# A change to a kernel

A Trainium2 kernel in raw Bass. Each change is traced through the code before it is run; then its result is given, and at the end why.

## The inputs

From the reference program:

~~~python
kernel_name = 'mk_lm_tower_d2_tok_ids512_r4_80dea3'
~~~

The reference program's inputs, by name, type and shape:

~~~text
x: int32 [1, 2048]
L0_tok_weights: float32 [64, 128]
L0_attn_Wq: float32 [128, 128]
L0_attn_bq: float32 [128]
L0_attn_Wk: float32 [128, 128]
L0_attn_bk: float32 [128]
L0_attn_Wv: float32 [128, 128]
L0_attn_bv: float32 [128]
L0_attn_Wo: float32 [128, 128]
L0_attn_bo: float32 [128]
L0_attn_gamma: float32 [128]
L0_attn_beta: float32 [128]
L0_ffn_w_gate: float32 [64, 128]
L0_ffn_w1: float32 [64, 64, 128]
L0_ffn_w2: float32 [64, 64, 128]
L0_ffn_w3: float32 [64, 64, 128]
L0_ffn_w_sg: float32 [256, 128]
L0_ffn_w_su: float32 [256, 128]
L0_ffn_w_sd: float32 [128, 256]
L1_attn_ln_w: float32 [128]
L1_attn_ln_b: float32 [128]
L1_attn_in_proj_w: float32 [1536, 128]
L1_attn_conv_w: float32 [768, 3]
L1_attn_conv_b: float32 [768]
L1_attn_x_proj_w: float32 [24, 768]
L1_attn_dt_head_w: float32 [768, 8]
L1_attn_dt_head_b: float32 [768]
L1_attn_D_param: float32 [768]
L1_attn_reduce_w: float32 [128, 768]
L1_attn_wq: float32 [128, 128]
L1_attn_wk: float32 [128, 128]
L1_attn_wv: float32 [128, 128]
L1_attn_W1: float32 [8, 16, 16]
L1_attn_b1: float32 [8, 1, 16]
L1_attn_ttt_norm_w: float32 [8, 16]
L1_attn_ttt_norm_b: float32 [8, 16]
L1_attn_lr_w: float32 [8, 1, 128]
L1_attn_lr_b: float32 [8]
L1_attn_token_idx_delta: float32 [8]
L1_attn_post_norm_w: float32 [128]
L1_attn_post_norm_b: float32 [128]
L1_attn_qnet_w: float32 [128, 128]
L1_attn_gain_q_w: float32 [128, 128]
L1_attn_gain_k_w: float32 [128, 128]
L1_ffn_W_q: float32 [128, 1024]
L1_ffn_keys: float32 [8, 64, 2, 64]
L1_ffn_down_embed: float32 [16384, 128]
L1_ffn_up_embed: float32 [16384, 128]
~~~

## The kernel

This version passes the check below. Parts that the changes do not touch are left out, as marked.

~~~python
from contextlib import ExitStack
import numpy as np
import concourse.bass as bass
from concourse import mybir
F32 = mybir.dt.float32
BF16 = mybir.dt.bfloat16
I32 = mybir.dt.int32
ACT = mybir.ActivationFunctionType
ALU = mybir.AluOpType
AX_X = mybir.AxisListType.X
T = 2048
D = 128
VOCAB = 64
# ... lines 14 to 29 left out
    def sb(self, name, shape, dt=F32):
        return self.stack.enter_context(self.nc.sbuf_tensor(f"{self.tag}_{name}", shape, dt))
    def ps(self, name, shape, dt=F32):
        return self.stack.enter_context(self.nc.psum_tensor(f"{self.tag}_{name}_ps", shape, dt))
    def sem(self, name):
        self.sems.append(self.flags.enter_context(self.nc.semaphore(f"{self.tag}_{name}")))
        return self.sems[-1]
def clear_ended(engine):
    for scope in Scope.ended:
        for sem in scope.sems:
# ... lines 40 to 64 left out
def layer_norm(nc, tag, src, dst, ones_over_d, eps, gamma=None, beta=None, add_to=None):
    HALF = CH // 2
    with Scope(nc, tag) as s:
        centred = s.sb("centred", [D, NCH, CH])
        squared = s.sb("squared", [D, NCH, CH])
        std, rstd = s.sb("std", [D, CH]), s.sb("rstd", [D, CH])
        eps_col = s.sb("eps", [D, 1])
        spread = s.sb("spread", [D, NCH, D])
        mean_ps = s.ps("mean", [D, NCH, CH])
        var_ps = s.ps("var", [D, CH])
# ... lines 75 to 79 left out
        half = lambda k: slice(k * HALF, (k + 1) * HALF)
        pair = lambda k: slice(2 * k, 2 * k + 2)
# ... lines 82 to 147 left out
U = VOCAB
NP = CH
HEADS = 8
DH = D // HEADS
HT = T // HEADS
SPLIT = 6 * DH
MAXROWS = SPLIT + 2 * HEADS
ABSENT = -1e30
def norm_columns(nc, tag, src, dst, n, ones_over_d, eps, gamma=None, beta=None, add_to=None):
    with Scope(nc, tag) as s:
        centred, squared, std, rstd = (s.sb(x, [D, n]) for x in ("centred", "squared", "std", "rstd"))
        eps_col = s.sb("eps", [D, 1])
        mean_ps, var_ps = s.ps("mean", [D, CH]), s.ps("var", [D, CH])
        S = {x: s.sem(x) for x in "eps_set mean_ready centred_ready squared_ready var_ready std_ready rstd_ready scaled done".split()}
        with nc.Block() as block:
            @block.gpsimd
            def _(pool):
                clear_ended(pool)
                pool.memset(eps_col[:], eps).then_inc(S["eps_set"], 1)
            @block.tensor
            def _(pe):
                nc.tensor.matmul(mean_ps[:, 0:n], ones_over_d[:], src, start=True, stop=True).then_inc(S["mean_ready"], 1)
                pe.wait_ge(S["squared_ready"], 1)
                nc.tensor.matmul(var_ps[:, 0:n], ones_over_d[:], squared[:], start=True, stop=True).then_inc(S["var_ready"], 1)
            @block.scalar
            def _(act):
                act.wait_ge(S["centred_ready"], 1)
                nc.scalar.activation(squared[:], centred[:], ACT.Square).then_inc(S["squared_ready"], 1)
                act.wait_ge(S["eps_set"], 1)
                act.wait_ge(S["var_ready"], 1)
                nc.scalar.activation(std[:], var_ps[:, 0:n], ACT.Sqrt, bias=eps_col[:]).then_inc(S["std_ready"], 1)
            @block.vector
            def _(dve):
                dve.wait_ge(S["mean_ready"], 1)
                nc.vector.tensor_tensor(centred[:], src, mean_ps[:, 0:n], ALU.subtract).then_inc(S["centred_ready"], 1)
                dve.wait_ge(S["std_ready"], 1)
                nc.vector.reciprocal(rstd[:], std[:]).then_inc(S["rstd_ready"], 1)
                dve.wait_ge(S["rstd_ready"], 1)
                if gamma is None:
                    nc.vector.tensor_tensor(dst, centred[:], rstd[:], ALU.mult).then_inc(S["done"], 1)
                    return
                nc.vector.scalar_tensor_tensor(out=centred[:], in0=centred[:], scalar=gamma, in1=rstd[:],
                                               op0=ALU.mult, op1=ALU.mult).then_inc(S["scaled"], 1)
                dve.wait_ge(S["scaled"], 1)
                if add_to is None:
                    nc.vector.tensor_scalar(dst, centred[:], beta, None, ALU.add).then_inc(S["done"], 1)
                else:
                    wide = lambda x: x.rearrange("p (a b) -> p a b", b=U)
                    nc.vector.scalar_tensor_tensor(out=wide(dst), in0=wide(centred[:]), scalar=beta, in1=add_to,
                                                   op0=ALU.add, op1=ALU.add).then_inc(S["done"], 1)
def embed(nc, ids, table_t, words, onehot, first, beside):
    with Scope(nc, "emb") as s:
# ... lines 200 to 202 left out
        loaded, words_loaded, vocab_set, cast, done = (s.sem(n) for n in ("loaded", "words_loaded", "vocab_set", "cast", "done"))
        with nc.Block() as block:
# ... lines 205 to 214 left out
            def _(pool):
                clear_ended(pool)
                for b in range(2):
                    pool.iota(vocab_i[b * U:(b + 1) * U, :], pattern=[[0, 1]], base=0, channel_multiplier=1).then_inc(vocab_set, 1)
            @block.vector
            def _(dve):
                dve.wait_ge(vocab_set, 2)
                nc.vector.tensor_copy(vocab_f[:], vocab_i[:]).then_inc(cast, 1)
                dve.wait_ge(cast, 1)
                dve.wait_ge(loaded, 16)
# ... lines 225 to 244 stand in the diff
        count, absent = s.sb("count", [D, HEADS]), s.sb("absent", [D, HEADS])
        absent_diag = s.sb("absent_diag", [U, HEADS, U])
        q_all = s.sb("q_all", [D, NP], BF16)
        k_all = s.sb("k_all", [D, HEADS, NP], BF16)
        t0, t1 = s.sb("t0", [D, 2, NP]), s.sb("t1", [D, 2, NP])
        part1, part2 = s.sb("part1", [D, 2, NP], BF16), s.sb("part2", [D, 2, NP], BF16)
        v_words = s.sb("v_words", [D, NB, DH])
        v_all = s.sb("v_all", [D, HEADS, NB, 4 * DH])
        word_max = s.sb("word_max", [D, NB, U])
        masked = s.sb("masked", [D, NB, HEADS, U])
        neg_max = s.sb("neg_max", [D, NB, HEADS])
        neg_parts = s.sb("neg_parts", [D, NB, HEADS, 2], BF16)
# ... lines 257 to 281 stand in the diff
                nc.gpsimd.tensor_copy(k_all[SPLIT:MAXROWS].rearrange("p h n -> p (h n)"),
                                      chooser_f[SPLIT:MAXROWS, :]).then_inc(S["chooser_ready"], 1)
            @block.tensor
            def _(pe):
                pe.wait_ge(loaded, ATT_LOADED)
                for a, w in enumerate((wk, wq)):
                    for c in range(HEADS):
                        mm = nc.tensor.matmul(proj_ps[:, a, c * U:(c + 1) * U], w[:, c * D:(c + 1) * D], xn2[:, 0:U],
# ... lines 290 to 303 left out
                for b in range(NB):
                    mm = nc.tensor.transpose(misc_ps[:].bitcast(BF16)[0:2 * HEADS, b * D:(b + 1) * D],
                                             neg_parts[:, b].rearrange("p h x -> p (h x)"), ident[:])
                mm.then_inc(S["turned"], 1)
                def scores(u):
                    pair, kb, x = u // (2 * NB), u // 2 % NB, u % 2
# ... lines 310 to 313 left out
                def values(u):
                    pair, kb, x = u // (2 * NB), u // 2 % NB, u % 2
                    pe.wait_ge(S["exp_done"], u + 1)
                    if kb == 0 and pair >= 2:
                        pe.wait_ge(S["ctx_ready"], 2 * (pair - 1))
                    nc.tensor.matmul(acc_ps[64 * x:64 * x + 64, pair % 2, :], v_all[:, 2 * pair + x, kb, :], probs[:, u % 4, :],
                                     start=(kb == 0), stop=(kb == NB - 1), skip_group_check=True).then_inc(S["pv_done"], 1)
                pe.wait_ge(S["word_max_ready"], NB)
# ... lines 322 to 329 stand in the diff
                    values(u)
                    values(u + 1)
# ... lines 332 to 342 stand in the diff
                    act.wait_ge(S["t0_ready"], a + 1)
                    nc.scalar.activation(part1[:, a, :], t0[:, a, :], ACT.Copy).then_inc(S["part1_ready"], 1)
                for a in range(2):
                    act.wait_ge(S["t1_ready"], a + 1)
                    nc.scalar.activation(part2[:, a, :], t1[:, a, :], ACT.Copy).then_inc(S["part2_ready"], 1)
# ... lines 348 to 351 left out
                nc.scalar.activation(q_all[SPLIT:MAXROWS, :], misc_ps[:].bitcast(BF16)[0:2 * HEADS, 0:NP],
                                     ACT.Copy).then_inc(S["rows_ready"], 1)
                act.wait_ge(S["absent_ready"], 1)
                for u in range(UNITS):
                    pair, x = u // (2 * NB), u % 2
                    act.wait_ge(S["st_ready"], u + 1)
                    if u >= 4:
# ... lines 359 to 364 stand in the diff
                V.reduce_sum(count[:], onehot[:].rearrange("p (h t) -> p h t", t=HT), AX_X).then_inc(S["counted"], 1)
                dve.wait_ge(S["counted"], 1)
                V.tensor_scalar(absent[:], count[:], 0.5, ABSENT, ALU.is_lt, ALU.mult).then_inc(S["absent_ready"], 1)
                dve.wait_ge(loaded, ATT_LOADED)
                dve.wait_ge(S["absent_ready"], 1)
                V.tensor_tensor(absent_diag[:], ident_f[0:U, 0:U].unsqueeze(1).broadcast_to([U, HEADS, U]),
                                absent[0:U, :].unsqueeze(2).broadcast_to([U, HEADS, U]), ALU.mult).then_inc(S["diag_ready"], 1)
# ... lines 372 to 391 left out
                    V.tensor_tensor(v_words[rows], heads(v_ps[rows, 0:D]), heads(bv[rows, :]), ALU.add).then_inc(S["v_words_ready"], 1)
# ... lines 393 to 401 left out
                V.tensor_reduce(neg_max[:].rearrange("p b h -> p (b h)"), masked[:].rearrange("p b h i -> p (b h) i"), AX_X, ALU.max,
# ... lines 403 to 405 left out
                dve.wait_ge(S["first_part"], 1)
                V.tensor_tensor(neg_parts[:, :, :, 1], neg_max[:], neg_parts[:, :, :, 0], ALU.subtract).then_inc(S["second_part"], 1)
# ... lines 408 to 429 stand in the diff
        total, nmean, var, rstd = (s.sb(x, [D, NCH]) for x in ("total", "nmean", "var", "rstd"))
        eps = s.sb("eps", [D, 1])
        turn_ps, tok_ps = s.ps("turn", [D, 2, CH]), s.ps("tok", [D, 6, CH])
        S = {n: s.sem(n) for n in ("cleared eps_set turn_ready words_ready total_ready nmean_ready centred_ready var_ready "
                                   "std_ready rstd_ready scaled_ready h_ready x_ready h_stored x_stored").split()}
        by_head = lambda ap: ap.rearrange("p (c x t) -> p c x t", x=2, t=HT)
        half = lambda ap, k: ap[:, 2 * k * D:(2 * k + 2) * D]
        pair = lambda ap, k: ap[:, 2 * k:2 * k + 2]
        wide = lambda ap, k: pair(ap, k).unsqueeze(2).broadcast_to([D, 2, D])
        by_tile = lambda ap: ap.rearrange("p (t d) -> p t d", d=D)
        cols = lambda c: slice(c * CH, (c + 1) * CH)
        bank = lambda x, c: tok_ps[:, c if x == 0 else (4 + c) % 6, :]
        with nc.Block() as block:
# ... lines 443 to 450 left out
            def _(pe):
                for k in range(2):
                    for t in range(2):
                        mm = nc.tensor.transpose(turn_ps[:, k, t * D:(t + 1) * D], src[:, (2 * k + t) * D:(2 * k + t + 1) * D],
# ... lines 455 to 461 left out
                for c in range(NCH):
                    pe.wait_ge(S["scaled_ready"], c // 2 + 1)
                    if c >= 2:
                        pe.wait_ge(S["h_stored"], c - 1)
                    nc.tensor.matmul(bank(1, c), scaled[:, c * D:(c + 1) * D], onehot[:, cols(c)], start=True,
                                     stop=True).then_inc(S["x_ready"], 1)
            @block.scalar
            def _(act):
# ... lines 470 to 478 stand in the diff
                                                 bias=nmean[:, t:t + 1], accum_out=var[:, t:t + 1])
                    x.then_inc(S["var_ready"], 1)
                    act.wait_ge(S["var_ready"], k + 1)
                    nc.scalar.activation(pair(rstd, k), pair(var, k), ACT.Sqrt, scale=(1.0 + EPS_2) / D,
                                         bias=eps[:]).then_inc(S["std_ready"], 1)
                for c in range(NCH):
                    act.wait_ge(S["x_ready"], c + 1)
                    nc.scalar.activation(xn[:, cols(c)], bank(1, c), ACT.Identity, scale=scale,
                                         bias=shift).then_inc(S["x_stored"], 1)
            @block.vector
# ... lines 489 to 494 stand in the diff
                    V.tensor_scalar(pair(nmean, k), pair(total, k), -1.0 / D, None, ALU.mult).then_inc(S["nmean_ready"], 1)
                    dve.wait_ge(S["nmean_ready"], k + 1)
                    V.tensor_tensor(by_tile(half(centred, k)), by_tile(half(words, k)), wide(nmean, k),
                                    ALU.add).then_inc(S["centred_ready"], 1)
                def scale_rows(k):
                    dve.wait_ge(S["std_ready"], k + 1)
                    V.reciprocal(pair(rstd, k), pair(rstd, k)).then_inc(S["rstd_ready"], 1)
# ... lines 502 to 504 left out
                def keep(c):
                    dve.wait_ge(S["h_ready"], c + 1)
                    V.tensor_copy(h[:, cols(c)], bank(0, c)).then_inc(S["h_stored"], 1)
# ... lines 508 to 514 left out
def lay_out_attention(inp):
# ... lines 516 to 520 left out
    masks = np.zeros((D, 4), np.float32)
# ... lines 522 to 525 left out
    chooser = np.zeros((HEADS, 2, HEADS, NP), np.float32)
    for h in range(HEADS):
        chooser[h, :, h] = 1.0
    return {
        "ids": a["x"].astype(np.int32).reshape(T),
        "table_t": np.ascontiguousarray(a["L0_tok_weights"].T),
# ... lines 532 to 540 stand in the diff
EXPERTS = 64
INTER = 64
PAIRS = EXPERTS // 2
TOP_K = 6
BIG = 3.0e38
TT = T // D
def router(nc, w_gate, row_masks, loaded, ident, xn, comb_a, comb_b):
    TT = NP // D
    with Scope(nc, "rt") as s:
# ... lines 550 to 556 left out
        total = s.sb("total", [D, TT])
# ... lines 558 to 562 left out
        S = {n: s.sem(n) for n in ("scores_ready stored top_ready cut left_ready shifted exp_ready "
                                   "chosen_ready masked total_ready inverse_ready weight_ready turned part_ready "
                                   "rest_ready a_ready rest2_ready b_ready").split()}
        wide = lambda ap: ap.broadcast_to([D, TT, EXPERTS])
        with nc.Block() as block:
# ... lines 568 to 571 left out
            def _(pe):
                pe.wait_ge(loaded, 32)
                for t in range(TT):
                    mm = nc.tensor.matmul(score_ps[:, t, :], xn[:, t * D:(t + 1) * D], w_gate[:],
# ... lines 576 to 591 left out
            def _(dve):
                dve.wait_ge(S["scores_ready"], 1)
                nc.vector.tensor_copy(score[:], score_ps[:]).then_inc(S["stored"], 1)
# ... lines 595 to 620 left out
                nc.vector.scalar_tensor_tensor(out=rest[:], in0=part[:], scalar=row_masks[:, 0:1],
                                               in1=comb_ps[:], op0=ALU.mult,
                                               op1=ALU.add).then_inc(S["rest_ready"], 1)
                dve.wait_ge(S["a_ready"], 1)
                nc.vector.tensor_tensor(rest2[:], rest[:], comb_a[:],
                                        ALU.subtract).then_inc(S["rest2_ready"], 1)
                dve.wait_ge(S["rest2_ready"], 1)
                nc.vector.tensor_scalar(comb_b[:], rest2[:], row_masks[:, 1:2], None,
                                        ALU.mult).then_inc(S["b_ready"], 1)
# ... lines 630 to 636 stand in the diff
        gate = s.sb("gate", [D, 2, NP])
        gated = s.sb("gated", [D, 2, NP])
        hidden = s.sb("hidden", [D, 2, NP])
        x1_ps, x3_ps, cb_ps = s.ps("x1", [D, 2, CH]), s.ps("x3", [D, 2, CH]), s.ps("cb", [D, 2, CH])
        out_ps = s.ps("out", [D, CH])
        S = {n: s.sem(n) for n in ("pick_ready x1_ready x3_ready cb_ready gate_ready gated_ready hidden_ready "
                                   "out_done stored").split()}
        with nc.Block() as block:
# ... lines 645 to 693 left out
            def _(dve):
                for n in range(ITEMS):
# ... lines 696 to 700 left out
                    if n < 2:
                        nc.vector.tensor_tensor(hidden[:, b, :], gate[:, b, :], x3_ps[:, b, :], ALU.mult).then_inc(S["gated_ready"], 1)
                        dve.wait_ge(S["gated_ready"], n + 1)
                        dve.sem_inc(S["hidden_ready"], 1)
                        continue
                    nc.vector.tensor_tensor(gated[:, b, :], gate[:, b, :], x3_ps[:, b, :], ALU.mult).then_inc(S["gated_ready"], 1)
                    dve.wait_ge(S["gated_ready"], n + 1)
# ... lines 708 to 714 stand in the diff
    routed = np.stack([w1.transpose(0, 2, 1), w3.transpose(0, 2, 1), w2], axis=2)
    sg, su, sd = a["L0_ffn_w_sg"], a["L0_ffn_w_su"], a["L0_ffn_w_sd"]
    shared = np.stack([np.stack([sg[i * D:(i + 1) * D].T, su[i * D:(i + 1) * D].T, sd[:, i * D:(i + 1) * D].T], 1)
                       for i in range(2)])
    packed = np.concatenate([shared, routed]).reshape((2 + PAIRS) * D, 3 * D)
    masks = np.zeros((D, 2), np.float32)
# ... lines 721 to 726 left out
PK_HEADS = 8
N_KEYS = 64
TOPK = 16
GROUPS = 2 * PK_HEADS
# ... lines 731 to 733 left out
CAND = sum(ROWS)
NSIM = GROUPS * N_KEYS
def product_key_weights(s):
    return {n: s.sb(f"pk_{n}", shape) for n, shape in dict(
        wq=[N_KEYS, GROUPS, D], keys=[N_KEYS, GROUPS, N_KEYS], up=[CAND, D], w=[D, NSIM + CAND]).items()}
def fetch_product_keys(sp, dram, k, loaded):
    flat = lambda ap: ap.rearrange("p a b -> p (a b)")
    for dst, src in ((flat(k["wq"][:]), "pk_wq"), (flat(k["keys"][:]), "pk_keys"), (k["up"][:], "pk_up"),
                     (k["w"][:, NSIM:], "pk_down")):
        sp.dma_start(dst, dram[src]).then_inc(loaded, 16)
def product_keys(nc, weights, ident, xn, h, out):
    with Scope(nc, "pk") as s:
# ... lines 746 to 749 left out
        for b in range(2):
            buf.append({n: s.sb(f"{n}{b}", shape) for n, shape in dict(
# ... lines 752 to 754 left out
                scaled=[D, PK_HEADS, CAND], quarter=[D, PK_HEADS // 2, CAND], pair=[D, PK_HEADS // 4, CAND],
# ... lines 756 to 758 left out
        out_ps = s.ps("out", [D, CH])
        S = {n: s.sem(n) for n in ("sims_ready xd_ready top_a cut_a top1_done "
                                   "cand_ready gelu_ready top_b cut_b top_c cut_c shifted exp_ready lowered others_ready masked "
                                   "total inverse scaled quartered paired wt_ready gwt_ready out_ready copied stored").split()}
        flat = lambda ap: ap.rearrange("p a b -> p (a b)")
        tile = lambda n: slice(n * D, n * D + D)
        with nc.Block() as block:
# ... lines 766 to 769 left out
                    sp.dma_start(out[tile(n), :], tokens[:, n, :]).then_inc(S["stored"], 16)
                sp.wait_ge(S["stored"], 16 * TT)
            @block.gpsimd
            def _(pool):
                clear_ended(pool)
                P = nc.gpsimd
# ... lines 776 to 815 left out
                    P.tensor_tensor(B["scaled"][:], B["masked"][:],
                                    B["inverse"][:].unsqueeze(2).broadcast_to([D, PK_HEADS, CAND]),
                                    ALU.mult).then_inc(S["scaled"], 1)
# ... lines 819 to 826 left out
                    P.tensor_tensor(B["pair"][:], B["quarter"][:, 0:PK_HEADS // 4, :], B["quarter"][:, PK_HEADS // 4:, :],
                                    ALU.add).then_inc(S["paired"], 1)
# ... lines 829 to 857 left out
                        mm = nc.tensor.matmul(wt_ps[:, 0:D], buf[n % 2]["pair"][:, g, :], ident[:], start=(g == 0),
                                              stop=(g == PK_HEADS // 4 - 1), skip_group_check=True)
# ... lines 860 to 974 left out
    wq = a["L1_ffn_W_q"].T.reshape(GROUPS, N_KEYS, D).transpose(1, 0, 2).reshape(N_KEYS, GROUPS * D)
# ... lines 976 to 979 left out
MB = 8
NMB = T // MB
RW = MB * HEADS
QUAD = 4
EXT = DH + 1
TTT_EPS = 1e-6
WIN = 5
GROUP = 3
BAND = D + 2 * WIN
# ... lines 989 to 1015 left out
        S = {x: s.sem(x) for x in (
            "norm_loaded gains_loaded lr_loaded pk_loaded projected cos_done sin_done rotated kv_done target_done "
            "ev_ready ev_stored lr_ready lr_stored eta_done eta_k_done edges sc_ready sc_masked mx_ready nmx_ready "
            "ex_ready inv_ready g_ready diag_ready out_ready stored pk_ready pk_stored consts padded prep prepared "
            "krow_ready set small_done").split()}
        cols = lambda c: slice(c * CH, (c + 1) * CH)
        order, at = [], {}
# ... lines 1023 to 1165 left out
                    mm = nc.tensor.matmul(pr[x // 8][:, x % 8 * N_KEYS:(x % 8 + 1) * N_KEYS], pk["wq"][:, x, :], pk["keys"][:, x, :],
                                          start=(x % 8 == 0), stop=(x % 8 == 7), skip_group_check=True)
# ... lines 1168 to 1296 left out
                    V.tensor_copy(gain[:, cols(c)], (pr[2], pr[3], pr[4], sc_ps)[c][:]).then_inc(S["stored"], 1)
# ... lines 1298 to 1304 left out
    for dst, src in ((k["head_cols"][:], "ttt_head_cols"), (k["head_rows"][:], "ttt_head_rows"),
                     (k["mask_ab"][:].rearrange("p a b c -> p (a b c)"), "ttt_mask_ab"),
                     (k["tok"][:, 0:MB], "ttt_inv"), (k["g"][:], "ttt_g"),
                     (k["w0"][:, 0:DH], "ttt_w0"), (k["b0"][RW:D, 0:DH], "ttt_b0")):
# ... lines 1309 to 1314 left out
        raw=[s.sb(f"raw{b}", [D, QUAD, 2, MB]) for b in range(2)],
# ... lines 1316 to 1323 left out
    for half, (src, off) in enumerate(((kT, MB), (qT, 0))):
# ... lines 1325 to 1327 left out
        P.tensor_copy(chain["raw"][b][:, :, half, :], x)
# ... lines 1329 to 1340 left out
        i_ = P.tensor_tensor(chain["up"][b][0:RW, j], kr[:, j, :].unsqueeze(1).broadcast_to([RW, HEADS, DH]),
                             constants["head_rows"][:].unsqueeze(2).broadcast_to([RW, HEADS, DH]), ALU.mult)
# ... lines 1343 to 1358 left out
        first, kq, raw, ab, up, bup, em, g2, z_part, grad = (chain[x] for x in (
            "first", "kq", "raw", "ab", "up", "bup", "em", "g2", "z_part", "grad"))
# ... lines 1361 to 1370 left out
        S = {n: s.sem(n) for n in (
            "kq_ready em_ready up_ready bup_ready gram_ready ab_ready z_ready z_stored var_done "
            "gz_done prod_done prod2_done r2_done root_done gzc_done zr_done factor_done cr_done w_done "
            "part_done grad_done state_ready zbar_ready w_stored zbar_stored").split()}
# ... lines 1375 to 1543 left out
        scaled = s.sb("scaled", [D, NCH, CH])
        var = s.sb("var", [D, NCH, CH // DH])
        eps = s.sb("eps", [D, 1])
        turn_ps = s.ps("turn", [D, NCH, CH])
# ... lines 1548 to 1660 left out
NT = 6
NS = 8
K3 = 3 * NS
XD = 96 + K3
# ... lines 1665 to 1812 left out
                def split(c):
                    cols = slice(c * CH, (c + 1) * CH)
                    dve.wait_ge(S["part1_ready"], c + 1)
                    nc.vector.scalar_tensor_tensor(out=rest[:, cols], in0=part1[:, cols], scalar=masks[:, 0:1],
                                                   in1=xd[:, cols], op0=ALU.mult, op1=ALU.add).then_inc(S["rest_ready"], 1)
# ... lines 1818 to 1846 left out
def longhorn_scan(nc, weights, loaded, ident, xn, xc, xd, xd_parts, picks, h_red, beside):
# ... lines 1848 to 1852 left out
    ST, QS = 3, 3
# ... lines 1854 to 2144 left out
def lay_out_lh(inp):
# ... lines 2146 to 2152 left out
    for j in range(3):
        for copy in range(3 if j else 1):
            at = 32 * j + NS * copy
# ... lines 2156 to 2164 left out
    masks = np.zeros((XD, 2), np.float32)
# ... lines 2166 to 2176 left out
    return {
# ... lines 2178 to 2185 left out
        "lh_spread": spread.reshape(D, NCH * XD),
        "gn_q": np.ascontiguousarray(a["L1_attn_gain_q_w"].T), "gn_k": np.ascontiguousarray(a["L1_attn_gain_k_w"].T),
        "gn_band": band, "qnet": np.ascontiguousarray(a["L1_attn_qnet_w"].T),
    }
def tower(nc, dram, out):
# ... lines 2191 to 2202 stand in the diff
            moe_w = [a.sb(f"moe_w{b}", [D, 3, D]) for b in range(WB)]
# ... lines 2204 to 2228 stand in the diff
            tp_loaded = a.sem("tp_loaded")
            constants, constants_loaded = chain_constants(a), a.sem("constants_loaded")
            def fetch_projections(sp):
                for dst, src in zip(tp_weights, ("ttt_wk", "ttt_wkp", "ttt_wq", "ttt_wqp", "ttt_wv")):
                    sp.dma_start(dst[:], dram[src]).then_inc(tp_loaded, 16)
                fetch_constants(sp, dram, constants, constants_loaded)
            with Scope(nc, "l1s") as b:
# ... lines 2236 to 2240 left out
                longhorn_inputs(nc, dram, xn, xc, xd, xd_parts, picks,
                                beside=lambda sp: fetch_longhorn(sp, dram, ls_weights, ls_loaded))
                longhorn_scan(nc, ls_weights, ls_loaded, ident, xn, xc, xd, xd_parts, picks, h_red, beside=fetch_projections)
            gain = a.sb("gain", [D, T])
            hidden = a.sb("hidden", [D, T])
            pk = product_key_weights(a)
            qnet, qnet_loaded = a.sb("qnet", [D, D]), a.sem("qnet_loaded")
            with Scope(nc, "l1t") as b:
# ... lines 2249 to 2252 left out
                raw = b.sb("raw", [D, T])
# ... lines 2254 to 2264 left out
                with Scope(nc, "gn") as e:
                    ttt_prepare(nc, dram, tp_weights, tp_loaded, constants, constants_loaded, ident, xn, kT, qT, rows, eta,
                                kv=hidden, trig=(raw, tokens[:].rearrange("p a b -> p (a b)")),
                                gn=(spare[:, 0:T], spare[:, T:2 * T + 2 * WIN]), sc=e.sb("sc", [D, TT, BAND]), gain=gain,
                                chain=chain, pk=pk, turned=turned, beside=fetch_for_finish)
# ... lines 2270 to 2276 stand in the diff
                layer_norm(nc, "ln_g", h, xn, ones_over_d, 1e-5)
                product_keys(nc, pk, ident, xn, h, out)
    clear_all(nc)
def kernel(**inputs):
# ... lines 2281 to 2287 left out
    for name, a in laid_out.items():
        arrays[f"in_{name}"] = np.ascontiguousarray(a)
        dram[name] = nc.dram_tensor(f"in_{name}", a.shape, mybir.dt.from_np(a.dtype), kind="ExternalInput").ap()
# ... lines 2291 to 2294 left out
~~~

## The check

Each version is built for the chip and then run in the instruction-level simulator with its race detector on. The run must end, and the outputs must be finite and agree with the reference within bounds. A version can fail by a data race, a semaphore race, a deadlock, NaN or inf, wrong values, a read of memory that it has not written, or a refusal by the build. The simulator fills memory that was never written with NaN and refuses most reads of bytes that still belong to an earlier tile. The race detector takes semaphore waits and drains, with what follows from them, as order. Queue order serves between TensorE's matmuls and transposes, except in the row-tile case below; on another engine it does not order a compute instruction's write after an earlier compute instruction's read, whatever the distance. It also counts as data races, when nothing orders them, two engines on one PSUM bank and 32-partition quadrant, reads included; two matmuls from different row tiles of one tiling mode into one bank and quadrant; and two Pool instructions in which different Q7 cores both read or both write the same 16 partitions, the cores being counted from each operand's start partition. A wait on an engine's compute instruction covers its earlier compute instructions. Most reads of SBUF or PSUM bytes last written under another tensor's name are refused, padding included.

## Change 1, to the kernel above

~~~diff
--- before.py
+++ after.py
@@ -225,20 +225,23 @@
                 nc.vector.tensor_scalar(onehot[:], ids_i[:], vocab_f[:, 0:1], None, ALU.is_equal).then_inc(done, 1)
 def attention_weights(s):
     return {n: s.sb(f"att_{n}", shape) for n, shape in dict(
-        wq=[D, HEADS * D], wk=[D, HEADS * D], bq=[D, HEADS], bk=[D, HEADS], wv=[D, D], bv=[D, D], wo=[DH, HEADS, D],
-        bo=[D, 1], masks=[D, 4], chooser=[MAXROWS, HEADS * NP]).items()}
-ATT_LOADED = 16 * 10
+        wq=[D, HEADS * D], wk=[D, HEADS * D], bq=[D, HEADS], bk=[D, HEADS], wv=[D, D], bv=[D, D], wo=[D, D],
+        masks=[D, 4], chooser=[MAXROWS, HEADS * NP]).items()}
+ATT_LOADED = 16 * 9
 def fetch_attention(sp, dram, k, loaded):
     for dst, src in ((k["wk"][:], "att_wk"), (k["wq"][:], "att_wq"), (k["bk"][:], "att_bk"), (k["bq"][:], "att_bq"),
                      (k["masks"][:], "att_masks"), (k["wv"][:], "att_wv"), (k["chooser"][SPLIT:], "att_chooser"),
-                     (k["wo"][:].rearrange("p a b -> p (a b)"), "att_wo"), (k["bo"][:], "att_bo")):
+                     (k["wo"][:], "att_wo")):
         sp.dma_start(dst, dram[src]).then_inc(loaded, 16)
     sp.dma_start(k["bv"][:], dram["att_bv"].partition_broadcast(D)).then_inc(loaded, 16)
-def attention0(nc, weights, loaded, ident_f, xn2, onehot, ao, beside):
+def attention0(nc, weights, loaded, ident_f, xn2, words, onehot, lines, lines_loaded, hl, xl, beside):
     NB = NP // D
     UNITS = HEADS * NB
-    wq, wk, bq, bk, wv, bv, wo, bo, masks, chooser_f = (weights[n] for n in (
-        "wq", "wk", "bq", "bk", "wv", "bv", "wo", "bo", "masks", "chooser"))
+    TILES = HEADS // 2
+    PARTS = ((0, 2), (2, 3), (3, 4))
+    wq, wk, bq, bk, wv, bv, wo, masks, chooser_f = (weights[n] for n in (
+        "wq", "wk", "bq", "bk", "wv", "bv", "wo", "masks", "chooser"))
+    bo_row, gamma_row, beta_row = (lines[:, x, :] for x in range(3))
     with Scope(nc, "att") as s:
         ident = s.sb("ident", [D, D], BF16)
         ones = s.sb("ones", [U, D])
@@ -257,25 +260,39 @@
         probs = s.sb("probs", [D, 4, NP])
         rsum = s.sb("rsum", [D, NP])
         ctx = s.sb("ctx", [DH, HEADS, NP])
+        ctx_rows = s.sb("ctx_rows", [D, NP])
+        base, added, scaled, normed, squares = (s.sb(x, [D, TILES, D]) for x in ("base", "added", "scaled", "normed", "squares"))
+        total, nmean, var, rstd = (s.sb(x, [D, 2 * TILES]) for x in ("total", "nmean", "var", "rstd"))
+        eps_col, unread = s.sb("eps", [D, 1]), s.sb("unread", [D, 1])
         st_ps = s.ps("st", [D, 4, CH])
         acc_ps = s.ps("acc", [D, 2, CH])
         v_ps, misc_ps = s.ps("v", [D, CH]), s.ps("misc", [D, CH])
         proj_ps = acc_ps
+        tile_ps = [v_ps[:, 0:D], misc_ps[:, 0:D], st_ps[:, 0, 0:D], st_ps[:, 1, 0:D]]
+        turn_ps = [st_ps[:, 2, :], st_ps[:, 3, :], acc_ps[:, 0, :]]
+        moved = [s.sem(f"moved{p}") for p in range(TILES)]
         S = {n: s.sem(n) for n in (
             "zeroed ones_set ident_ready chooser_ready counted absent_ready diag_ready absent_spread proj_ready v_ready "
             "t0_ready part1_ready t1_ready part2_ready stacked copied v_words_ready v_all_ready s_ready word_max_ready "
             "masked_ready neg_ready first_part second_part turned rows_ready st_ready exp_done pv_done rsum_ready "
-            "ctx_ready out_ready out_stored").split()}
+            "ctx_ready base_turned base_ready eps_set out_ready added_ready total_ready nmean_ready squared std_ready "
+            "rstd_ready scaled_ready hl_ready normed_ready normed_turned xl_stored").split()}
         by_word = lambda ap: ap.rearrange("p (c i) -> p c i", i=U)
         with nc.Block() as block:
             @block.sync
             def _(sp):
                 beside(sp)
+                for p in range(TILES):
+                    sp.wait_ge(S["ctx_ready"], 2 * (p + 1))
+                    for c in range(HEADS):
+                        sp.dma_start(ctx_rows[DH * c:DH * c + DH, p * D:(p + 1) * D].rearrange("p (h i) -> p h i", i=U),
+                                     ctx[:, 2 * p:2 * p + 2, c * U:(c + 1) * U]).then_inc(moved[p], 16)
             @block.gpsimd
             def _(pool):
                 clear_ended(pool)
                 nc.gpsimd.memset(v_all[:], 0.0).then_inc(S["zeroed"], 1)
                 nc.gpsimd.memset(ones[:], 1.0).then_inc(S["ones_set"], 1)
+                nc.gpsimd.memset(eps_col[:], 1e-5).then_inc(S["eps_set"], 1)
                 pool.wait_ge(loaded, ATT_LOADED)
                 nc.gpsimd.tensor_copy(ident[:], ident_f[:]).then_inc(S["ident_ready"], 1)
                 pool.wait_ge(S["ident_ready"], 1)
@@ -322,8 +339,23 @@
                 pe.wait_ge(S["rows_ready"], 1)
                 pe.wait_ge(S["chooser_ready"], 1)
                 pe.wait_ge(S["copied"], HEADS - 1)
+                def output(p):
+                    pe.wait_ge(moved[p], 16 * HEADS)
+                    pe.wait_ge(S["base_ready"], 2)
+                    nc.tensor.matmul(tile_ps[p], ctx_rows[:, p * D:(p + 1) * D], wo[:], start=True, stop=True,
+                                     skip_group_check=True).then_inc(S["out_ready"], 1)
+                def turn(k):
+                    lo, hi = PARTS[k]
+                    pe.wait_ge(S["normed_ready"], k + 1)
+                    for t in range(lo, hi):
+                        mm = nc.tensor.transpose(turn_ps[k][:, (t - lo) * D:(t - lo + 1) * D], normed[:, t, :], ident_f[:])
+                    mm.then_inc(S["normed_turned"], 1)
                 for u in range(4):
                     scores(u)
+                pe.wait_ge(S["v_words_ready"], 2)
+                for n, x in enumerate((xn2, words)):
+                    mm = nc.tensor.transpose(v_ps[:, (n + 1) * D:(n + 2) * D], x[:], ident_f[:])
+                mm.then_inc(S["base_turned"], 1)
                 pe.wait_ge(S["v_all_ready"], 2)
                 pe.wait_ge(S["t0_ready"], 2)
                 for u in range(0, UNITS, 2):
@@ -332,11 +364,12 @@
                     if u + 4 < UNITS:
                         scores(u + 4)
                         scores(u + 5)
-                pe.wait_ge(S["ctx_ready"], HEADS)
-                for c in range(HEADS):
-                    mm = nc.tensor.matmul(misc_ps[:].rearrange("p (h i) -> p h i", i=U), wo[:, c, :], ctx[:, :, c * U:(c + 1) * U],
-                                          start=(c == 0), stop=(c == HEADS - 1))
-                mm.then_inc(S["out_ready"], 1)
+                    if u in (18, 26):
+                        output((u - 18) // 8)
+                output(2)
+                output(3)
+                for k in range(len(PARTS)):
+                    turn(k)
             @block.scalar
             def _(act):
                 for a in range(2):
@@ -359,6 +392,33 @@
                         act.wait_ge(S["pv_done"], u - 3)
                     nc.scalar.activation(probs[:, u % 4, :], st_ps[:, u % 4, :], ACT.Exp, scale=float(DH) ** -0.5,
                                          bias=absent[:, 2 * pair + x:2 * pair + x + 1]).then_inc(S["exp_done"], 1)
+                def deviation(k, second):
+                    lo, hi = PARTS[k]
+                    x, at = (hl, TILES) if second else (added, 0)
+                    n = 2 * k + second + 1
+                    act.wait_ge(S["nmean_ready"], n)
+                    for t in range(lo, hi):
+                        i_ = nc.scalar.activation(squares[:, t, :], x[:, t, :], ACT.Square, bias=nmean[:, at + t:at + t + 1],
+                                                  accum_out=var[:, at + t:at + t + 1])
+                    i_.then_inc(S["squared"], 1)
+                    act.wait_ge(S["squared"], n)
+                    nc.scalar.activation(rstd[:, at + lo:at + hi], var[:, at + lo:at + hi], ACT.Sqrt, scale=1.0 / D,
+                                         bias=eps_col[:]).then_inc(S["std_ready"], 1)
+                def keep(k):
+                    lo, hi = PARTS[k]
+                    act.wait_ge(S["normed_turned"], k + 1)
+                    nc.scalar.activation(xl[:, lo * D:hi * D], turn_ps[k][:, 0:(hi - lo) * D], ACT.Copy).then_inc(S["xl_stored"], 1)
+                act.wait_ge(S["eps_set"], 1)
+                nc.scalar.activation(unread[:], eps_col[:], ACT.Sqrt)
+                deviation(0, 0)
+                deviation(0, 1)
+                deviation(1, 0)
+                keep(0)
+                deviation(1, 1)
+                deviation(2, 0)
+                keep(1)
+                deviation(2, 1)
+                keep(2)
             @block.vector
             def _(dve):
                 V = nc.vector
@@ -408,22 +468,78 @@
                 dve.wait_ge(S["zeroed"], 1)
                 dve.wait_ge(S["v_words_ready"], 2)
                 by_head = count[:].unsqueeze(2).unsqueeze(3).broadcast_to([D, HEADS, NB, DH])
-                V.tensor_tensor(v_all[:, :, :, 0:DH], v_words[:].unsqueeze(1).broadcast_to([D, HEADS, NB, DH]), by_head,
+                V.tensor_tensor(v_all[:, :, :, 2 * DH:3 * DH], v_words[:].unsqueeze(1).broadcast_to([D, HEADS, NB, DH]), by_head,
                                 ALU.mult).then_inc(S["v_all_ready"], 1)
-                V.tensor_copy(v_all[:, :, :, 2 * DH:3 * DH], by_head).then_inc(S["v_all_ready"], 1)
-                for pair in range(HEADS // 2):
+                V.tensor_copy(v_all[:, :, :, 0:DH], by_head).then_inc(S["v_all_ready"], 1)
+                dve.wait_ge(S["base_turned"], 1)
+                dve.wait_ge(lines_loaded, 48)
+                for x, line in enumerate((bo_row, beta_row)):
+                    V.tensor_tensor(base[:, x, :], v_ps[:, (x + 1) * D:(x + 2) * D], line, ALU.add).then_inc(S["base_ready"], 1)
+                def context(pair):
                     dve.wait_ge(S["pv_done"], 2 * NB * (pair + 1))
+                    if pair:
+                        dve.wait_ge(S["ctx_ready"], 2 * pair)
+                    V.reciprocal(rsum[0:64 + DH, :], acc_ps[0:64 + DH, pair % 2, :]).then_inc(S["rsum_ready"], 1)
+                    dve.wait_ge(S["rsum_ready"], pair + 1)
                     for x in range(2):
-                        h, at = 2 * pair + x, 64 * x
-                        V.reciprocal(rsum[at:at + DH, :], acc_ps[at + 32:at + 32 + DH, pair % 2, :]).then_inc(S["rsum_ready"], 1)
-                        dve.wait_ge(S["rsum_ready"], h + 1)
-                        V.tensor_tensor(ctx[:, h, :], acc_ps[at:at + DH, pair % 2, :], rsum[at:at + DH, :],
-                                        ALU.mult).then_inc(S["ctx_ready"], 1)
-                dve.wait_ge(S["out_ready"], 1)
-                V.scalar_tensor_tensor(out=by_word(ao[:]), in0=by_word(misc_ps[:]), scalar=bo[:],
-                                       in1=xn2[:, 0:U].unsqueeze(1).broadcast_to([D, HEADS, U]), op0=ALU.add,
-                                       op1=ALU.add).then_inc(S["out_stored"], 1)
-def to_tokens(nc, ident, onehot, src, scale, shift, h, xn):
+                        V.tensor_tensor(ctx[:, 2 * pair + x, :], acc_ps[64 * x + 32:64 * x + 32 + DH, pair % 2, :],
+                                        rsum[64 * x:64 * x + DH, :], ALU.mult).then_inc(S["ctx_ready"], 1)
+                def add_words(t):
+                    dve.wait_ge(S["out_ready"], t + 1)
+                    V.tensor_tensor(added[:, t, :], tile_ps[t], base[:, 0, :], ALU.add).then_inc(S["added_ready"], 1)
+                def mean(k, second):
+                    lo, hi = PARTS[k]
+                    x, at = (hl, TILES) if second else (added, 0)
+                    n = 2 * k + second + 1
+                    dve.wait_ge(S["hl_ready"] if second else S["added_ready"], hi)
+                    V.reduce_sum(total[:, at + lo:at + hi], x[:, lo:hi, :], AX_X).then_inc(S["total_ready"], 1)
+                    dve.wait_ge(S["total_ready"], n)
+                    V.tensor_scalar(nmean[:, at + lo:at + hi], total[:, at + lo:at + hi], -1.0 / D, None,
+                                    ALU.mult).then_inc(S["nmean_ready"], 1)
+                def inverse(k, second):
+                    lo, hi = PARTS[k]
+                    at, n = TILES * second, 2 * k + second + 1
+                    dve.wait_ge(S["std_ready"], n)
+                    V.reciprocal(rstd[:, at + lo:at + hi], rstd[:, at + lo:at + hi]).then_inc(S["rstd_ready"], 1)
+                    dve.wait_ge(S["rstd_ready"], n)
+                def first_norm(k):
+                    lo, hi = PARTS[k]
+                    dve.wait_ge(S["nmean_ready"], 2 * k + 1)
+                    for t in range(lo, hi):
+                        V.scalar_tensor_tensor(out=scaled[:, t, :], in0=added[:, t, :], scalar=nmean[:, t:t + 1], in1=gamma_row,
+                                               op0=ALU.add, op1=ALU.mult).then_inc(S["scaled_ready"], 1)
+                    inverse(k, 0)
+                    dve.wait_ge(S["scaled_ready"], hi)
+                    for t in range(lo, hi):
+                        V.scalar_tensor_tensor(out=hl[:, t, :], in0=scaled[:, t, :], scalar=rstd[:, t:t + 1], in1=base[:, 1, :],
+                                               op0=ALU.mult, op1=ALU.add).then_inc(S["hl_ready"], 1)
+                    mean(k, 1)
+                def second_norm(k):
+                    lo, hi = PARTS[k]
+                    inverse(k, 1)
+                    for t in range(lo, hi):
+                        i_ = V.tensor_scalar(normed[:, t, :], hl[:, t, :], nmean[:, TILES + t:TILES + t + 1],
+                                             rstd[:, TILES + t:TILES + t + 1], ALU.add, ALU.mult)
+                    i_.then_inc(S["normed_ready"], 1)
+                context(0)
+                context(1)
+                dve.wait_ge(S["base_ready"], 2)
+                add_words(0)
+                context(2)
+                add_words(1)
+                mean(0, 0)
+                context(3)
+                first_norm(0)
+                add_words(2)
+                mean(1, 0)
+                second_norm(0)
+                first_norm(1)
+                add_words(3)
+                mean(2, 0)
+                second_norm(1)
+                first_norm(2)
+                second_norm(2)
+def to_tokens(nc, ident, onehot, src, hl, scale, shift, h, xn):
     EPS_1, EPS_2 = 1e-5, 1e-6
     with Scope(nc, "tok") as s:
         words, centred, scaled, squares = (s.sb(x, [D, NP]) for x in ("words", "centred", "scaled", "squares"))
@@ -470,9 +586,6 @@
                 act.wait_ge(S["eps_set"], 1)
                 nc.scalar.activation(rstd[:, 0:1], eps[:], ACT.Sqrt)
                 for k in range(2):
-                    act.wait_ge(S["turn_ready"], k + 1)
-                    nc.scalar.activation(half(words, k), turn_ps[:, k, 0:2 * D], ACT.Copy).then_inc(S["words_ready"], 1)
-                for k in range(2):
                     act.wait_ge(S["nmean_ready"], k + 1)
                     for t in range(2 * k, 2 * k + 2):
                         x = nc.scalar.activation(squares[:, t * D:(t + 1) * D], words[:, t * D:(t + 1) * D], ACT.Square,
@@ -489,6 +602,9 @@
             def _(dve):
                 V = nc.vector
                 def centre(k):
+                    dve.wait_ge(S["turn_ready"], k + 1)
+                    V.tensor_tensor(by_tile(half(words, k)), by_tile(turn_ps[:, k, 0:2 * D]), hl[:, 2 * k:2 * k + 2, :],
+                                    ALU.add).then_inc(S["words_ready"], 1)
                     dve.wait_ge(S["words_ready"], k + 1)
                     V.reduce_sum(pair(total, k), by_tile(half(words, k)), AX_X).then_inc(S["total_ready"], 1)
                     dve.wait_ge(S["total_ready"], k + 1)
@@ -532,9 +648,8 @@
         "att_wq": rep(a["L0_attn_Wq"]), "att_wk": rep(a["L0_attn_Wk"]),
         "att_bq": repb(a["L0_attn_bq"]), "att_bk": repb(a["L0_attn_bk"]),
         "att_wv": np.ascontiguousarray(a["L0_attn_Wv"].T), "att_bv": a["L0_attn_bv"],
-        "att_wo": np.ascontiguousarray(a["L0_attn_Wo"].T.reshape(HEADS, DH, D).transpose(1, 0, 2)).reshape(DH, HEADS * D),
-        "att_bo": a["L0_attn_bo"].reshape(D, 1),
-        "att_gamma": a["L0_attn_gamma"].reshape(D, 1), "att_beta": a["L0_attn_beta"].reshape(D, 1),
+        "att_wo": np.ascontiguousarray(a["L0_attn_Wo"].T),
+        "att_bo": a["L0_attn_bo"], "att_gamma": a["L0_attn_gamma"], "att_beta": a["L0_attn_beta"],
         "att_masks": masks, "att_chooser": chooser.reshape(2 * HEADS, HEADS * NP), "ident": np.eye(D, dtype=np.float32),
         "ones_over_d": np.full((D, D), 1.0 / D, np.float32),
     }
@@ -630,7 +745,7 @@
 WB = 4
 def fetch_expert(sp, dram, w, w_loaded, n):
     sp.dma_start(w[n % WB][:].rearrange("p b d -> p (b d)"), dram["moe_w"][n * D:(n + 1) * D, :]).then_inc(w_loaded[n % WB], 16)
-def experts(nc, dram, w, w_loaded, ident, ident_loaded, xn, h, comb_a, comb_b):
+def experts(nc, dram, w, w_loaded, ident, ident_loaded, xn, out, comb_a, comb_b):
     ITEMS = 2 + PAIRS
     with Scope(nc, "moe") as s:
         pick = s.sb("pick", [D, EXPERTS * INTER], BF16)
@@ -708,7 +823,7 @@
                     dve.wait_ge(S["cb_ready"], n - 1)
                     nc.vector.tensor_tensor(hidden[:, b, :], gated[:, b, :], cb_ps[:, b, :], ALU.mult).then_inc(S["hidden_ready"], 1)
                 dve.wait_ge(S["out_done"], ITEMS)
-                nc.vector.tensor_tensor(h[:], h[:], out_ps[:], ALU.add).then_inc(S["stored"], 1)
+                nc.vector.tensor_copy(out[:], out_ps[:]).then_inc(S["stored"], 1)
 def lay_out_moe(inp):
     a = {k: np.asarray(v) for k, v in inp.items()}
     w1, w3, w2 = (a[f"L0_ffn_{n}"].reshape(PAIRS, D, D) for n in ("w1", "w3", "w2"))
@@ -2191,12 +2306,14 @@
     with Scope(nc, "top") as s:
         h, xn = s.sb("h", [D, T]), s.sb("xn", [D, T])
         ones_over_d, ident = s.sb("ones_over_d", [D, D]), s.sb("ident", [D, D])
-        norms = s.sb("norms", [D, 6])
+        norms = s.sb("norms", [D, 4])
         norms_loaded = s.sem("norms_loaded")
         with Scope(nc, "l0") as a:
             onehot = a.sb("onehot", [D, T])
             words, xw = a.sb("words", [D, 2 * U]), a.sb("xw", [D, 2 * U])
-            ao, hl, xl = (a.sb(n, [D, NP]) for n in ("ao", "hl", "xl"))
+            moe_out, xl = (a.sb(n, [D, NP]) for n in ("moe_out", "xl"))
+            hl = a.sb("hl", [D, HEADS // 2, D])
+            lines, lines_loaded = a.sb("lines", [D, 3, D]), a.sem("lines_loaded")
             comb_a, comb_b = a.sb("comb_a", [D, NP], BF16), a.sb("comb_b", [D, NP], BF16)
             att, att_loaded = attention_weights(a), a.sem("att_loaded")
             w_gate, row_masks, rt_loaded = a.sb("rt_w_gate", [D, EXPERTS]), a.sb("rt_masks", [D, 2]), a.sem("rt_loaded")
@@ -2204,25 +2321,24 @@
             moe_ident = a.sb("moe_ident", [D, EXPERTS])
             moe_loaded, moe_ident_loaded = [a.sem(f"moe_w{b}_loaded") for b in range(WB)], a.sem("moe_ident_loaded")
             def fetch_after_attention(sp):
-                for n, name in enumerate(("att_gamma", "att_beta", "ln1_w", "ln1_b", "post_w", "post_b")):
+                for n, name in enumerate(("att_bo", "att_gamma", "att_beta")):
+                    sp.dma_start(lines[:, n, :], dram[name].partition_broadcast(D)).then_inc(lines_loaded, 16)
+                for n, name in enumerate(("ln1_w", "ln1_b", "post_w", "post_b")):
                     sp.dma_start(norms[:, n:n + 1], dram[name]).then_inc(norms_loaded, 16)
                 for dst, src in ((w_gate, "rt_gate"), (row_masks, "rt_masks")):
                     sp.dma_start(dst[:], dram[src]).then_inc(rt_loaded, 16)
                 sp.dma_start(moe_ident[:], dram["moe_ident"]).then_inc(moe_ident_loaded, 16)
                 for n in range(WB):
                     fetch_expert(sp, dram, moe_w, moe_loaded, n)
-                sp.wait_ge(norms_loaded, 16 * 6)
+                sp.wait_ge(norms_loaded, 16 * 4)
             embed(nc, dram["ids"], dram["table_t"], words, onehot,
                   first=((ones_over_d[:], dram["ones_over_d"]), (ident[:], dram["ident"])),
                   beside=lambda sp: fetch_attention(sp, dram, att, att_loaded))
             norm_columns(nc, "ln_a", words[:], xw[:], 2 * U, ones_over_d, 1e-5)
-            attention0(nc, att, att_loaded, ident, xw, onehot, ao, beside=fetch_after_attention)
-            norm_columns(nc, "ln_b", ao[:], hl[:], NP, ones_over_d, 1e-5, gamma=norms[:, 0:1], beta=norms[:, 1:2],
-                         add_to=words[:, 0:U].unsqueeze(1).broadcast_to([D, HEADS, U]))
-            norm_columns(nc, "ln_c", hl[:], xl[:], NP, ones_over_d, 1e-5)
+            attention0(nc, att, att_loaded, ident, xw, words, onehot, lines, lines_loaded, hl, xl, beside=fetch_after_attention)
             router(nc, w_gate, row_masks, rt_loaded, ident, xl, comb_a, comb_b)
-            experts(nc, dram, moe_w, moe_loaded, moe_ident, moe_ident_loaded, xl, hl, comb_a, comb_b)
-            to_tokens(nc, ident, onehot, hl, norms[:, 2:3], norms[:, 3:4], h, xn)
+            experts(nc, dram, moe_w, moe_loaded, moe_ident, moe_ident_loaded, xl, moe_out, comb_a, comb_b)
+            to_tokens(nc, ident, onehot, moe_out, hl, norms[:, 0:1], norms[:, 1:2], h, xn)
         with Scope(nc, "l1a") as a:
             h_red = a.sb("h_red", [D, T])
             tp_weights = [a.sb(n, [D, D]) for n in ("tp_wk", "tp_wkp", "tp_wq", "tp_wqp", "tp_wv")]
@@ -2270,7 +2386,7 @@
                 ttt_chain(nc, constants, chain, ident, kT, qT, rows, eta, zbar, scratch, tokens, piece_written, tokens_read)
                 ttt_finish(nc, g_col, b_col, cols_loaded, ident, qT, zbar, scratch, tokens, piece_written, tokens_read, raw,
                            beside=lambda sp: sp.dma_start(qnet[:], dram["qnet"]).then_inc(qnet_loaded, 16))
-                layer_norm(nc, "ln_f", raw, hidden, ones_over_d, TTT_EPS, gamma=norms[:, 4:5], beta=norms[:, 5:6])
+                layer_norm(nc, "ln_f", raw, hidden, ones_over_d, TTT_EPS, gamma=norms[:, 2:3], beta=norms[:, 3:4])
             mix(nc, qnet, qnet_loaded, h_red, hidden, gain, h)
             with Scope(nc, "l1f") as b:
                 xn = b.sb("xn", [D, T])
~~~

### Trace

1. The hunks, in order.
 - Weights: `wo` becomes [D, D], `bo` goes, `ATT_LOADED` becomes 144.
 - `attention0` head: new `ctx_rows`, `base`, `added`, `scaled`, `normed`, `squares`, statistics columns, four `moved` semaphores. `tile_ps` lies on `v_ps`, `misc_ps`, `st_ps` 0 and 1; `turn_ps` on `st_ps` 2, 3 and `acc_ps` 0.
 - SP: eight DMAs per pair, `ctx` to `ctx_rows`. Pool: memset of `eps_col`.
 - PE: two base transposes, `output(p)`, `turn(k)`. ACT: `deviation`, `keep`.
 - DVE: halves of `v_all` exchanged, one reciprocal over 80 partitions, both norms per word row.
 - `to_tokens`: DVE adds `hl` to the turned `src`. `experts`: a plain copy out.
 - Host layout and `tower`: `lines`, `moe_out`, four `norms` columns.

2. Load counts. `fetch_attention` issues wk, wq, bk, bq, masks, wv, chooser, wo = 8, plus bv = 9, so 144 is right. `lines_loaded` gets 3 x 16 = 48, the awaited value. `norms` gets 4 x 16 = 64, and its later readers use columns 0 to 3. These close.

3. Is the projection the same sum? The DMA puts `ctx[:, 2p:2p+2, c*U:(c+1)*U]`, shape [16, 2, 64], at partitions 16c..16c+15, columns 128p..128p+127. `wo` is `Wo.T`, row 16c+d. One K=128 matmul therefore gives row (head, word) and column feature, the transpose of the old result. Each DMA's SBUF side steps partitions only in dim 0. `moved[p]` must reach 128 = 8 x 16, all the increments that exist, so an early partial count cannot pass it.

4. Can the loop deadlock? With UNITS = 32, PE waits for `v_words_ready` 2 and turns the base; DVE writes `base` and then runs `context(0)`, which waits for `pv_done` 8. SP has only `norms_loaded` ahead of its loop. At u = 18, `output(0)` needs `ctx_ready` 2, which follows units 0..7. `add_words(0)` follows `context(1)`, which needs `pv_done` 16. At u = 24, `values` needs `ctx_ready` 4, already supplied by `context(1)`. At u = 26, `output(1)` needs `moved[1]`, again from `context(1)`. `context(2)` needs 24 units, `context(3)` needs 32. `output(2)` and `output(3)` follow them. No cycle.

5. Statistics order. DVE emits means (0,0), (0,1), (1,0), (1,1), (2,0), (2,1), numbered 1..6. ACT takes deviations in that order. The inverses wait for `std_ready` 1, 2, 3, 4, 5, 6. PE's `turn(0)` needs `normed_ready` 1 after `output(3)`; `second_norm(0)` needs only `add_words(2)` and ACT. `keep(0)` comes after `deviation(1, 0)`, whose mean precedes `second_norm(0)`. `squares` is rewritten only after `act.wait_ge(S["squared"], n)`. This closes.

6. PSUM banks. `output(0)` writes `v_ps` while DVE might read its base columns: `pe.wait_ge(S["base_ready"], 2)` closes it. `misc_ps` was read by ACT, and `rows_ready` covers that. `st_ps` 0 and 1 were last read by exps 28 and 29, slots 2 and 3 by 30 and 31; the final `values` wait for `exp_done` up to 32. `acc_ps` bank 0 was last read in `context(2)`; `turn(2)` follows `normed_ready` 3, later on DVE. The Trainium skill's PSUM page makes bank x quadrant the unit to guard, and these waits guard it.

7. Norm values. `base[:, 0]` is xn2 turned plus bo, and `base[:, 1]` is words turned plus beta. `added` gets base 0; `hl` = (added - mean) * gamma * rstd + words + beta. This equals the old chain. `normed` turned back supplies `xl`. In `to_tokens`, turned `moe_out` plus `hl[:, 2k:2k+2, :]` equals the old turned sum; `words_ready` is now incremented by DVE and ACT reads `words` after `nmean_ready`. Values agree.

8. The widened reciprocal: what lies in all 80 rows? `values` writes 64 rows at 64x from `v_all[:, head, kb, :]`, which has 64 columns. The writers are `memset(v_all[:], 0.0)`, counts into 0:16 and count times value into 32:48. Columns 16:32 and 48:64 stay 0.0.
 For x = 0, `acc_ps` rows 0..15 hold denominators, 32..47 numerators, and rows 16..31 and 48..63 are sums of finite probability times 0.0, exactly zero. For x = 1, rows 64..79 are denominators.

9. Does `V.reciprocal(rsum[0:64 + DH, :], acc_ps[0:64 + DH, pair % 2, :])` touch the zero rows? The slice is 0:80, so it takes rows 16..31 and 48..63: 32 partitions x 512 columns of 1/0, which is inf. The removed code took `acc_ps[at + 32:at + 32 + DH]`, 16 denominator rows only, so it never met them. The infs arise at pair 0 on every schedule.

10. Do the infs reach an output? The multiply reads `rsum[64 * x:64 * x + DH, :]`, rows 0..15 and 64..79, all finite. Its PSUM operand at 64x+32 selects the numerators. The infs stay unread in `rsum`. Final outputs would be right; the instruction itself nevertheless writes non-finite values along the way. The Trainium skill does not say what a reciprocal of zero gives; arithmetic says inf.

11. `rsum` reuse: `dve.wait_ge(S["ctx_ready"], 2 * pair)` orders the next reciprocal after earlier multiplies. PSUM is eight banks, 4 + 2 + 1 + 1. `eps_col` is covered by `eps_set`, and `unread` is only written.

12. Weighing. Synchronisation, banks, counts and algebra close. The certain anomaly is inf written into `rsum` by the first `context(0)`. If only final outputs were tested it would be harmless; where non-finite values on the way count, it stops there. The forecast is inf on the way, at the 80-row reciprocal over zero padding columns of `v_all`, with a real residual chance of passing.

Verdict before the run: it produces NaN or inf (chance of passing: 32 in 100).

### Result

The version passed the check. It also gave the right result on a Trainium2 chip.

## Why change 1 passed

A near version failed with a data race:

~~~text
RaceCondition: Single-core race (core 0)
WRITE(att_rsum) without proper synchronization with prior op READ(att_rsum) which is DVE instruction #30, but this WRITE is only synchronized with DVE instructions through #29.
Prior Instruction I-601 : DVE TensorTensor wait:S[att_rsum_ready]>=1 out=[dt.float32@att_ctx_set:[[4096, 16], [1, 512]]] in=[dt.float32@att_acc_ps_set+32768:[[1024, 16], [1, 512]], dt.float32@att_rsum_set:[[512, 16], [1, 512]]] op=AluOpType.mult  update:S[att_ctx_ready]++1
Current Instruction I-604 : DVE Reciprocal wait:S[att_pv_done]>=16 out=[dt.float32@att_rsum_set:[[512, 80], [1, 512]]] in=[dt.float32@att_acc_ps_set+512:[[1024, 80], [1, 512]]]  update:S[att_rsum_ready]++1
~~~

From that version to this one:

~~~diff
--- before.py
+++ after.py
@@ -264,5 +264,5 @@
         base, added, scaled, normed, squares = (s.sb(x, [D, TILES, D]) for x in ("base", "added", "scaled", "normed", "squares"))
         total, nmean, var, rstd = (s.sb(x, [D, 2 * TILES]) for x in ("total", "nmean", "var", "rstd"))
-        eps_col = s.sb("eps", [D, 1])
+        eps_col, unread = s.sb("eps", [D, 1]), s.sb("unread", [D, 1])
         st_ps = s.ps("st", [D, 4, CH])
         acc_ps = s.ps("acc", [D, 2, CH])
@@ -410,5 +410,5 @@
                     nc.scalar.activation(xl[:, lo * D:hi * D], turn_ps[k][:, 0:(hi - lo) * D], ACT.Copy).then_inc(S["xl_stored"], 1)
                 act.wait_ge(S["eps_set"], 1)
-                nc.scalar.activation(var[:, 0:1], eps_col[:], ACT.Sqrt)
+                nc.scalar.activation(unread[:], eps_col[:], ACT.Sqrt)
                 deviation(0, 0)
                 deviation(0, 1)
@@ -478,4 +478,6 @@
                 def context(pair):
                     dve.wait_ge(S["pv_done"], 2 * NB * (pair + 1))
+                    if pair:
+                        dve.wait_ge(S["ctx_ready"], 2 * pair)
                     V.reciprocal(rsum[0:64 + DH, :], acc_ps[0:64 + DH, pair % 2, :]).then_inc(S["rsum_ready"], 1)
                     dve.wait_ge(S["rsum_ready"], pair + 1)
~~~

The easiest place to break was `rsum`, one buffer that every `context(pair)` rewrites. For pair 1 the reciprocal writes rows 0 to 79 while both multiplies of pair 0 read 16-row slices of it. `dve.wait_ge(S["rsum_ready"], pair + 1)` covers only the reciprocal before those multiplies. The line that orders the next write is `dve.wait_ge(S["ctx_ready"], 2 * pair)`: for pair 1 it waits for 2, and pair 0 increments `ctx_ready` exactly twice.

The near version lacks that wait. Its message names I-604, the pair 1 reciprocal waiting for `att_pv_done` 16, against I-601, the first multiply of pair 0 (`acc_ps` offset 32768 is row 32 at 1024 per row). It was ordered only through DVE instruction #29, while the read is #30. `pv_done` comes from TensorE and says nothing about those reads.

The deciding rule is the check's own, borne out by the message: queue order on an engine other than TensorE does not order a compute instruction's write after an earlier compute instruction's read.

The zero rows give the widened reciprocal 1/0, but neither multiply reads them, and the outputs passed in the simulator and on the chip.

The trace in hindsight. Step 12 went wrong, resting on step 9. Step 9 correctly found that rows 16 to 31 and 48 to 63 of the reciprocal's input are zero, and step 10 correctly found that `rsum[64 * x:64 * x + DH, :]` selects only rows 0 to 15 and 64 to 79. Step 12 then assumed, without support, that a non-finite value in a lane nobody reads makes the version fail. The stated check asks for finite outputs that agree with the reference, and the printed slices already showed that nothing carries those lanes to an output. What value the reciprocal put there is not shown by any run.

Step 11 named the deciding wait but gave it one clause. It did not run pair 1 with numbers: write after two reads, `ctx_ready` 2. Step 4 leaves out that `context(3)` also stands behind `add_words(1)`, which needs `output(1)`; PE issues that at u = 26, before the last units, so the finding of no cycle stands.

To carry over. When a reciprocal is widened over unused rows, trace which rows later instructions read before calling an infinity there a failure. When its single output buffer is rewritten each pass, check that a wait or drain that covers its readers stands before the next write.
